# A change to a kernel

A Trainium2 kernel in Tile for eight cores. Each change is traced through the code before it is run; then its result is given, and at the end why.

## The inputs

The reference program's inputs, by name, type and shape, before any split over the cores:

~~~text
x: bfloat16 [8, 64, 128, 128]
L0_conv_w: bfloat16 [64, 64, 3, 3]
L0_conv_b: bfloat16 [64]
L1_conv_coef: bfloat16 [64, 8]
L1_conv_scale_base: bfloat16 [64]
L1_conv_scale_sp: bfloat16 [64]
L1_conv_bias: bfloat16 [64]
L2_conv_dw_w: bfloat16 [256, 1, 3, 3]
L2_conv_dw_b: bfloat16 [256]
L2_conv_pw_w: bfloat16 [256, 256, 1, 1]
L2_conv_pw_b: bfloat16 [256]
L2_conv_cv_w: bfloat16 [256, 256, 3, 3]
L2_conv_cv_b: bfloat16 [256]
L3_conv_embed_weight: bfloat16 [512, 64]
~~~

## The kernel

This version passes the check below. Parts that the changes do not touch are left out, as marked.

~~~python
import numpy as np
import ml_dtypes
import concourse.bass as bass
import concourse.tile as tile
from concourse import mybir
from concourse.libnrt import PhysicalAddress
from concourse.libnrt import logical_to_physical_core_id as l2p
from concourse.kernels.custom_comms.operand import get_peer_info
F = mybir.dt.float32
B = mybir.dt.bfloat16
H = mybir.dt.float16
I16 = mybir.dt.int16
I32 = mybir.dt.int32
U16 = mybir.dt.uint16
A = mybir.AluOpType
AF = mybir.ActivationFunctionType
AX = mybir.AxisListType.X
# ... lines 18 to 24 stand in the diff
    c = {}
    eye = np.eye(128, dtype=np.float32)
    p = np.arange(128)
    chA = 32 * (p // 64) + p % 32
    chB = 32 * (1 - p // 64) + p % 32
    par = (p // 32) % 2
    e64 = (p[:, None] % 64 == np.arange(64)[None, :]).astype(np.float32)
    c["grp"] = (chA[:, None] // 2 == chA[None, :] // 2).astype(np.float32) * 0.25
    c["grph"] = ((p % 64)[:, None] // 2 == (p % 64)[None, :] // 2).astype(np.float32) * 0.25
    k9 = np.arange(9)
    c["spl"] = np.broadcast_to(
        np.concatenate([(5.5 - k9) / 3.0, (k9 - 2.5) / 3.0,
                        np.array([2.5, 2, 1.5, 1, .5, 0, -.5, -1, -1.5, -2])]).astype(np.float32), (128, 28)).copy()
# ... lines 38 to 43 stand in the diff
        msk[p, kk, p % 32] = sg
    c["hmask"] = msk.astype(BF)
    c["rev"] = eye[::-1].astype(BF).copy()
    v = np.zeros((128, 4, 64), np.float32)
    a = np.arange(64)
# ... lines 49 to 53 left out
    c["idwt"] = v.astype(BF)
    s = np.zeros((128, 2, 64), np.float32)
    for i in range(2):
        s[p[par == i], i, chB[par == i]] = 1.0
    c["rsel"] = s.astype(BF)
    sel = np.zeros((128, 8, 64), np.float32)
    q = np.arange(64)
    for pb in range(8):
        sel[pb * 16 + q % 16, pb, q] = 1.0
    c["psel"] = sel.astype(np.float16)
    n = np.arange(512)
# ... lines 65 to 74 stand in the diff
    m[:, 2] = np.where(p % 64 == 0, BIG, 0.0)
    m[:, 3] = np.where(par == 0, 1.0, 0.0)
    c["msk"] = m
# ... lines 78 to 85 stand in the diff
            continue
# ... lines 87 to 92 stand in the diff
    if late:
        c.onb = p.tile([128, 128], B, name="onb")
        nc.gpsimd.memset(c.onb[:], 1.0)
    return c
def _gn(nc, grp, p, ps, st, eps_t, nm):
    g = ps.tile([128, 512], F, name="gnp", tag="small")
    nc.tensor.matmul(g[:, 0:2], lhsT=grp[:], rhs=st[:], start=True, stop=True)
# ... lines 100 to 102 left out
    nc.vector.tensor_tensor(v[:, 0:1], r[:, 0:1], r[:, 0:1], A.mult)
    nc.vector.tensor_tensor(v[:, 1:2], g[:, 1:2], v[:, 0:1], A.subtract)
    nc.vector.tensor_scalar(v[:, 1:2], v[:, 1:2], 0.0, 1e-5, A.max, A.add)
    nc.gpsimd.tensor_tensor(r[:, 1:2], v[:, 1:2], eps_t[:, 0:1], A.pow)
    nc.vector.scalar_tensor_tensor(r[:, 2:3], r[:, 0:1], -1.0, r[:, 1:2], A.mult, A.mult)
    return r
def _bn_to_st(nc, p, bn, nm):
    st = p.tile([128, 2], F, name="st_" + nm)
    mv = p.tile([128, 2], F, name="mv_" + nm)
    nc.vector.bn_aggr(mv[:], bn[:])
    nc.vector.tensor_copy(st[:, 0:1], mv[:, 0:1])
    nc.vector.scalar_tensor_tensor(st[:, 1:2], mv[:, 0:1], mv[:, 0:1], mv[:, 1:2], A.mult, A.add)
# ... lines 115 to 129 stand in the diff
    sc = p.tile([128, 3], F, name="l1sc")
    nc.vector.tensor_copy(sc[:], raw[:, 8:11])
    d = p.tile([128, 11], F, name="l1d")
    e = p.tile([128, 11], F, name="l1e")
    t9 = p.tile([128, 9], F, name="l1t")
    nc.vector.memset(d[:], 0.0)
    nc.vector.memset(e[:], 0.0)
    nc.vector.tensor_tensor(t9[:], cp[:, 1:10], cp[:, 0:9], A.subtract)
    nc.vector.tensor_scalar(d[:, 1:10], t9[:], 1.0 / 3.0, None, A.mult)
    nc.vector.tensor_tensor(e[:, 1:10], cp[:, 1:10], c.spl[:, 0:9], A.mult)
    nc.vector.tensor_tensor(t9[:], cp[:, 0:9], c.spl[:, 9:18], A.mult)
    nc.vector.tensor_tensor(e[:, 1:10], e[:, 1:10], t9[:], A.add)
    D = p.tile([128, 10], F, name="l1D")
    E = p.tile([128, 10], F, name="l1E")
# ... lines 144 to 149 left out
    w.cc = p.tile([128, 2], F, name="l1cc")
    t10 = p.tile([128, 10], F, name="l1t10")
    nc.vector.scalar_tensor_tensor(t10[:], wt[:, 0:10], 1.0, c.spl[:, 18:28], A.mult, A.mult, accum_out=w.cc[:, 0:1])
    nc.vector.scalar_tensor_tensor(t10[:], wt[:, 10:20], 1.0, c.spl[:, 18:28], A.mult, A.mult, accum_out=w.cc[:, 1:2])
    w.dg = p.tile([128, 21, 64], H, name="l1dg")
    for k in range(20):
        nc.vector.tensor_scalar(w.dg[:, k, :], c.e64h[:], wt[:, k:k + 1], None, A.mult)
    nc.vector.tensor_scalar(w.dg[:, 20, :], c.e64h[:], sc[:, 0:1], None, A.mult)
    swp = ps.tile([128, 512], F, name="swp", tag="small")
    e64f = p.tile([128, 64], F, name="e64f")
    nc.vector.tensor_copy(e64f[:], c.e64h[:])
    for r in range(2):
        nc.tensor.matmul(swp[64 - 64 * r:128 - 64 * r, 0:1], lhsT=e64f[64 * r:64 * r + 64, :],
                         rhs=w.cc[64 * r:64 * r + 64, 1:2], start=True, stop=True)
# ... lines 164 to 172 stand in the diff
        nc.sync.dma_start(out=dwr[b * 32:b * 32 + 32, :], in_=dwv[(1 - r) * 32:(1 - r) * 32 + 32, :])
# ... lines 174 to 186 stand in the diff
            cb = 1 - r if t == 0 else r
            src = ins["L2_conv_dw_b"][:].rearrange("(c k) -> c k", k=4)[cb * 32:cb * 32 + 32, 2 * t + kk:2 * t + kk + 1]
            nc.sync.dma_start(out=br[b * 32:b * 32 + 32, t:t + 1], in_=src)
        for kk in range(2):
            src = ins["L2_conv_cv_b"][:].rearrange("(c k) -> c k", k=4)[:, 2 * t + kk:2 * t + kk + 1]
            nc.sync.dma_start(out=br[kk * 64:kk * 64 + 64, 4 + t:5 + t], in_=src)
        nc.sync.dma_start(out=br[:, 2 + t:3 + t],
                          in_=ins["L2_conv_pw_b"][t * 128:t * 128 + 128].rearrange("(c o) -> c o", o=1))
    w.cv = p.tile([128, 12, 2, 2, 128], B, name="cvT")
# ... lines 196 to 218 stand in the diff
        w.pw = p.tile([128, 2, 2, 128], B, name="pwT")
        pst = ps.tile([128, 8, 128], B, name="pst", tag=tag, bufs=2)
        for kt in range(2):
            for mt in range(2):
                nc.tensor.transpose(pst[:, kt * 2 + mt, :],
                                    w.pwp[:, mt, kt, :, :, :].rearrange("p b k c -> p (b k c)"), c.idb[:])
        nc.vector.tensor_copy(w.pw[:].rearrange("p a b m -> p (a b) m"), pst[:, 0:4, :])
    def cv_w(mt):
        v = w.cvr[mt][:].rearrange("p i (r s) -> p r s i", s=3)
        t = w.wg[mt]
        sm = p.tile([128, 3, 256], F, name="wsum", tag="wsum", bufs=1)
        nc.vector.tensor_tensor(sm[:], v[:, :, 0, :], v[:, :, 2, :], A.add)
        nc.vector.tensor_tensor(t[:, :, 0, :], sm[:], v[:, :, 1, :], A.add)
        nc.vector.tensor_tensor(t[:, :, 1, :], sm[:], v[:, :, 1, :], A.subtract)
    def cv_t(ps, tag, part):
        mt, kt = part // 2, part % 2
        ks = slice(kt * 128, kt * 128 + 128)
        v = w.cvr[mt][:].rearrange("p i (r s) -> p r s i", s=3)
        for half in range(2):
# ... lines 238 to 250 left out
def _prep_l3(nc, c, p, stg, ps, ins):
    w = K()
    er = stg.tile([128, 4, 2, 64], B, name="er")
    for j in range(2):
        nc.sync.dma_start(out=er[:, :, j, :], in_=ins["L3_conv_embed_weight"][:, :].rearrange("(q n) c -> n q c", q=4))
    pe = ps.tile([128, 512], F, name="pe", tag="cvt", bufs=2)
# ... lines 257 to 259 left out
    w.tab = p.tile([128, 3, 512], B, name="etab")
# ... lines 261 to 263 left out
    nc.vector.tensor_copy(w.etf[:], w.tab[:, 1, :])
    w.esq = p.tile([128, 512], F, name="esq")
    nc.vector.scalar_tensor_tensor(w.esq[:], w.etf[:], -0.5, w.etf[:], A.mult, A.mult)
    w.one = p.tile([128, 128], F, name="onef")
# ... lines 268 to 276 stand in the diff
    s = xin[0].rearrange("c (r i) w -> i c r w", i=2)
    for k in range(4):
        for b in range(4):
            cb, i = b // 2, b % 2
# ... lines 281 to 391 stand in the diff
    P, M = PM
    with tc.tile_pool(name="l2w", bufs=1) as p:
        dws = p.tile([128, 2, 9, 64], B, name="dws")
        nc.vector.tensor_scalar(dws[:], w.dwm[:], gn[:, 1:2], None, A.mult)
        m2 = p.tile([128, 2], F, name="m2")
        nc.vector.tensor_scalar(m2[:, 0:1], gn[:, 0:1], 2.0, None, A.mult)
        for ap in (P[:, 0:1, :], P[:, 65:66, :], P[:, 1:65, 0:1], P[:, 1:65, 65:66]):
            nc.scalar.activation(ap, ap, AF.Identity, bias=m2[:, 0:1], scale=0.0)
        tb = p.tile([128, 2], F, name="tb")
        tbb = p.tile([128, 2], B, name="tbb")
        ws = p.tile([128, 1], F, name="ws")
        nc.vector.tensor_reduce(ws[:], w.dwf[:, 0:9], AX, A.add)
# ... lines 404 to 408 left out
        ub = p.tile([128, 2], F, name="ub")
# ... lines 410 to 424 left out
        with tc.tile_pool(name="l2p1", bufs=1, space=PSUM) as ps:
# ... lines 426 to 431 left out
            def dw(ch):
                ds = [ps.tile([128, 512], F, name="pd", tag="d", bufs=4) for t in range(2)]
                hs = (slice(0, 64), slice(64, 128))
                k = 0
                for dh in range(3):
                    for dc in range(3):
                        for t, r, d in ((0, 0, 0), (0, 1, 1), (1, 0, 1), (1, 1, 0)):
                            src = (P, M)[t]
                            nc.tensor.matmul(ds[t][hs[d], :], lhsT=dws[hs[r], t, dc * 3 + dh, :],
                                             rhs=src[hs[r], ch * 8 + dh:ch * 8 + dh + 8, dc:dc + 64],
                                             start=(k == 0), stop=(k == 8))
                        k += 1
# ... lines 444 to 453 stand in the diff
                for mt in range(2):
                    d = ps.tile([128, 512], F, name="pu", tag="u", bufs=2)
                    for kt in range(2):
# ... lines 457 to 466 stand in the diff
                if prev is not None:
                    pw(ch - 1, prev)
                    vt(4 * ch - 5 if ch > 1 else 0, 4 * ch - 1)
                prev = cur
                if ch < 2:
                    w.cv_w(ch)
                elif ch < 6:
                    w.cv_t(ps, "cvt", ch - 2)
            pw(7, prev)
            vt(27, 32)
            prep3(p, ps)
        with tc.tile_pool(name="l2p2", bufs=1, space=PSUM) as ps:
            xv = x[:].rearrange("p (r j q) -> p r q j", q=64, j=2)
            x3v = x3[:].rearrange("p (r i q j) -> p i r q j", i=2, q=64, j=2)
            def conv(g):
                ys = []
                for mt in range(2):
# ... lines 484 to 494 left out
                    nc.scalar.copy(s1[:], m[1][:])
                    ya = p.tile([128, 512], F, name="ya", tag="ya", bufs=2)
                    yb = p.tile([128, 512], F, name="yb", tag="yb", bufs=2)
                    nc.vector.tensor_tensor(ya[:], m[2][:], s1[:], A.add)
                    nc.vector.tensor_tensor(yb[:], s1[:], m[2][:], A.subtract)
                    nc.vector.tensor_tensor(ya[:], m[0][:], ya[:], A.add)
                    nc.vector.tensor_tensor(yb[:], yb[:], m[3][:], A.subtract)
                    y = p.tile([128, 8, 2, 64], B, name="y", tag="y%d" % mt, bufs=4)
                    for par, src in ((0, ya), (1, yb)):
                        nc.scalar.activation(y[:, :, par, :], src[:].rearrange("p (a q) -> p a q", q=64), AF.Gelu,
                                             bias=w.b[:, 4 + mt:5 + mt])
                    ys.append(y)
# ... lines 507 to 533 stand in the diff
            idwt(1, (y0, y2))
# ... lines 535 to 540 stand in the diff
        nc.vector.tensor_scalar(sm[:], w.one[:], gn[:, 2:3], None, A.mult)
# ... lines 542 to 564 stand in the diff
        bf = p.tile([128, 512], F, name="bf")
        bh = p.tile([128, 512], B, name="bh")
        br = p.tile([128, 512], B, name="br3")
        nc.scalar.activation(bf[:], pc[:], AF.Copy, scale=S[:, 0:1])
# ... lines 569 to 610 stand in the diff
                for pb in range(8):
                    nc.tensor.matmul(piv[h * 64:h * 64 + 64, pb, 0:n], lhsT=c.psel[:, pb, :], rhs=kh[:, h, 0:n],
                                     start=True, stop=True)
            ix = p.tile([128, 48], U16, name="ix", tag="ix", bufs=2)
            if n < 6:
                nc.vector.memset(ix[:], 0)
            nc.vector.tensor_copy(ix[:, 0:n * 8], pi[:, 0:n * 8])
            m = n * 128 if n == 6 else n * 128 + 4
            q = p.tile([128, 768], B, name="qv", tag="qv", bufs=2)
            nc.gpsimd.indirect_copy(q[:, 0:m], w.tab[:, 1, :], ix[:, 0:(m + 15) // 16], i_know_this_is_slow=True)
# ... lines 621 to 631 stand in the diff
    with tc.tile_pool(name="keep", bufs=1) as kp:
        with tc.tile_pool(name="mid", bufs=1) as mp:
# ... lines 634 to 659 stand in the diff
            bn3 = rpool.tile([128, 16, 6], F, name="bn3")
            am3 = rpool.tile([128, 8], F, name="am3")
            with tc.tile_pool(name="g2p", bufs=1, space=PSUM) as ps, tc.tile_pool(name="stg", bufs=1) as sp:
                gn2 = _gn(nc, c.grp, kp, ps, st2, mh, "b")
                w2.pw_t(ps, "wt")
            if dbg is not None and "x2" in dbg:
                nc.sync.dma_start(out=dbg["x2"][:, :], in_=x[:])
            w3 = K()
            _l2(tc, nc, c, w2, x, gn2, (P, M), x3, bn3, am3, lambda p, ps: w3.__dict__.update(
                _prep_l3(nc, c, kp, p, ps, ins).__dict__))
        if dbg is not None and "x3" in dbg:
            nc.sync.dma_start(out=dbg["x3"][:, :], in_=x3[:])
        with tc.tile_pool(name="g3p", bufs=1, space=PSUM) as ps:
            gn3 = _gn(nc, c.grph, kp, ps, _bn_to_st(nc, kp, bn3, "c"), mh, "c")
        def store(q, r0, r1, src, t0, t1):
            n = (t1 - t0) * 128
            d = out[r0:r1].rearrange("r c (h r2) w -> h c r (r2 w)", h=2)
            for h in range(2):
                q.dma_start(out=d[h][:, :, t0 * 128:t1 * 128], in_=src[h * 64:h * 64 + 64, :, 0:n])
        if single:
            _l3(tc, nc, c, w3, x3, gn3, am3, lambda g, x4, t0, t1: store(nc.sync, 0, 1, x4, t0, t1))
            rp.__exit__(None, None, None)
# ... lines 682 to 688 stand in the diff
                    n = (t1 - t0) * 128
                    for arm in tc.SwitchCoreId([mybir.EngineType.Pool, mybir.EngineType.SP]):
                        rank = arm.logical % 8
                        nl = arm.logical % 128
                        mk = lambda r: PhysicalAddress.from_phys(l2p(nl - nl % 8 + r, arm.node_id_4),
                                                                 node_id=arm.node_id_4)
# ... lines 695 to 701 stand in the diff
                                cc.wait_entry_barrier(synchronizes=laps)
# ... lines 703 to 709 stand in the diff
    body(tc, ins, outs)
~~~

## The check

Each version is built for the chip and then run in the instruction-level simulator with its race detector on. The run must end, and the outputs must be finite and agree with the reference within bounds. A version can fail by a data race, a semaphore race, a deadlock, NaN or inf, wrong values, a read of memory that it has not written, or a refusal by the build. The simulator fills memory that was never written with NaN and refuses most reads of bytes that still belong to an earlier tile. Tile gives a tile its slot at its first write; tiles of one tag take their slots in the order in which the code first writes them, while other ready work may be reordered; a deadlock over slots is found when the kernel is built. The race detector takes semaphore waits and drains, with what follows from them, as order. Queue order serves between TensorE's matmuls and transposes, except in the row-tile case below; on another engine it does not order a compute instruction's write after an earlier compute instruction's read, whatever the distance. It also counts as data races, when nothing orders them, two engines on one PSUM bank and 32-partition quadrant, reads included; two matmuls from different row tiles of one tiling mode into one bank and quadrant; and two Pool instructions in which different Q7 cores both read or both write the same 16 partitions, the cores being counted from each operand's start partition. A wait on an engine's compute instruction covers its earlier compute instructions. Most reads of SBUF or PSUM bytes last written under another tensor's name are refused, padding included.

## Change 1, to the kernel above

~~~diff
--- before.py
+++ after.py
@@ -18,7 +18,7 @@
 PSUM = bass.MemoryType.PSUM
 MAGIC = 12582912.0
 BF = ml_dtypes.bfloat16
-BIG = 1.5 * 2.0 ** 32
+BIG = 1.5 * 2.0 ** 26
 def input_shard_spec():
     return {"x": (("core_a", "core_b", "hbm"), None, None, None)}
 def _consts():
@@ -38,6 +38,7 @@
     c["e64h"] = e64.astype(np.float16)
     c["e64b"] = e64.astype(BF)
     c["idb"] = eye.astype(BF)
+    c["selc"] = np.stack([(np.arange(64)[:, None] == q[None, :]) for q in (chA, chB)], 1).astype(BF)
     msk = np.zeros((128, 2, 32), np.float32)
     for kk in range(2):
         sg = np.where((kk == 1) & (par == 1), -0.5, 0.5)
@@ -65,10 +66,12 @@
     rows = np.zeros((128, 512), np.float32)
     rows[p % 64 == 0] = -BIG
     rows2 = np.zeros((128, 512), np.float32)
-    rows2[p % 64 == 0] = (n // 256) * 256
-    rows2[p % 64 == 1] = n % 256
+    rows2[p % 64 == 0] = n // 64
     c["unb"] = rows.astype(BF)
     c["iot"] = rows2.astype(BF)
+    c["io64"] = np.broadcast_to(np.arange(64).astype(np.float32), (128, 64)).copy()
+    c["hsel"] = (p[:, None] // 64 == np.arange(2)[None, :]).astype(BF)
+    c["idf"] = eye
     m = np.zeros((128, 4), np.float32)
     m[:, 0] = np.where(p % 64 == 2, -1.0, 0.0)
     m[:, 1] = np.where((p % 64 == 1) | (p % 64 == 2), 1.0, 0.0)
@@ -78,8 +81,8 @@
     return c
 class K:
     pass
-FIRST = ("grp", "spl", "e64h", "e64b", "msk")
-def _load_consts(nc, p, late, c=None):
+FIRST = ("selc", "grp", "spl", "e64h", "e64b", "msk")
+def _load_consts(nc, p, late, c=None, gate=None):
     c = c or K()
     for n, arr in _consts().items():
         if (n not in FIRST) != bool(late):
@@ -87,6 +90,8 @@
         dt = {np.dtype(np.float32): F, np.dtype(BF): B, np.dtype(np.float16): H}[arr.dtype]
         t = p.tile(list(arr.shape), dt, name="c_" + n)
         d = nc.inline_tensor(arr, name="cd_" + n)
+        if gate is not None:
+            gate(t[:, 0, 0:1] if arr.ndim == 3 else t[:, 0:1])
         src = d[:, :, :] if arr.ndim == 3 else d[:, :]
         nc.sync.dma_start(out=t[:], in_=src)
         setattr(c, n, t)
@@ -115,15 +120,15 @@
     return st
 def _prep_l1(nc, c, p, ps, ins):
     w = K()
-    raw = p.tile([128, 12], B, name="l1raw")
-    for b in range(4):
-        q = slice(b * 32, b * 32 + 32)
-        cs = slice((b // 2) * 32, (b // 2) * 32 + 32)
-        nc.gpsimd.dma_start(out=raw[q, 0:8], in_=ins["L1_conv_coef"][cs, :])
-        for j, n in enumerate(("scale_base", "scale_sp")):
-            nc.gpsimd.dma_start(out=raw[q, 8 + j:9 + j], in_=ins["L1_conv_" + n][cs].rearrange("(c o) -> c o", o=1))
-        cs = slice((1 - b // 2) * 32, (1 - b // 2) * 32 + 32)
-        nc.gpsimd.dma_start(out=raw[q, 10:11], in_=ins["L1_conv_bias"][cs].rearrange("(c o) -> c o", o=1))
+    raw64 = p.tile([64, 12], B, name="l1raw")
+    nc.gpsimd.dma_start(out=raw64[:, 0:8], in_=ins["L1_conv_coef"][:, :])
+    for j, n in enumerate(("scale_base", "scale_sp", "bias")):
+        nc.gpsimd.dma_start(out=raw64[:, 8 + j:9 + j], in_=ins["L1_conv_" + n][:].rearrange("(c o) -> c o", o=1))
+    rp = ps.tile([128, 512], F, name="rawp", tag="small")
+    nc.tensor.matmul(rp[:, 0:10], lhsT=c.selc[:, 0, :], rhs=raw64[:, 0:10], start=True, stop=True)
+    nc.tensor.matmul(rp[:, 10:11], lhsT=c.selc[:, 1, :], rhs=raw64[:, 10:11], start=True, stop=True)
+    raw = p.tile([128, 11], F, name="l1rawf")
+    nc.vector.tensor_copy(raw[:], rp[:, 0:11])
     cp = p.tile([128, 10], F, name="l1cp")
     nc.vector.memset(cp[:], 0.0)
     nc.vector.tensor_copy(cp[:, 1:9], raw[:, 0:8])
@@ -164,9 +169,10 @@
     w.co = p.tile([128, 1], F, name="l1co")
     nc.vector.tensor_tensor(w.co[:], swp[:, 0:1], sc[:, 2:3], A.add)
     return w
-def _prep_l2(nc, c, p, ps, ins):
+def _prep_l2(nc, c, p, ps, ins, gate):
     w = K()
     dwr = p.tile([128, 36], B, name="dwr")
+    gate(dwr[:, 0:1])
     dwv = ins["L2_conv_dw_w"][:, :, :, :].rearrange("(c k) o h w -> c (k o h w)", k=4)
     for b in range(4):
         r = b // 2
@@ -174,13 +180,16 @@
     w.cvr = []
     for mt in range(2):
         cvr = p.tile([128, 256, 9], B, name="cvr%d" % mt)
+        gate(cvr[:, 0, 0:1])
         for kk in range(2):
             src = ins["L2_conv_cv_w"][:, :, :, :].rearrange("(c k) i h w -> k c i (h w)", k=4)[2 * mt + kk]
             nc.sync.dma_start(out=cvr[kk * 64:kk * 64 + 64, :, :], in_=src)
         w.cvr.append(cvr)
     pwr = p.tile([128, 2, 256], B, name="pwr")
+    gate(pwr[:, 0, 0:1])
     nc.sync.dma_start(out=pwr[:], in_=ins["L2_conv_pw_w"][:, :, :, :].rearrange("(t o) i h w -> o t (i h w)", t=2))
     br = p.tile([128, 6], B, name="br")
+    gate(br[:, 0:1])
     for t in range(2):
         for b in range(4):
             r, kk = b // 2, b % 2
@@ -196,23 +205,23 @@
     w.wg = [p.tile([128, 3, 2, 256], B, name="wg%d" % m) for m in range(2)]
     def finish():
         w.dwf = p.tile([128, 36], F, name="dwf")
-        nc.gpsimd.tensor_copy(w.dwf[:], dwr[:])
+        nc.vector.tensor_copy(w.dwf[:], dwr[:])
         w.dwm = p.tile([128, 2, 9, 64], B, name="dwm")
         for t in range(2):
             for kk in range(2):
                 k = 2 * t + kk
-                nc.gpsimd.tensor_tensor(w.dwm[:, t, :, kk * 32:kk * 32 + 32],
+                nc.vector.tensor_tensor(w.dwm[:, t, :, kk * 32:kk * 32 + 32],
                                         c.hmask[:, kk, :].unsqueeze(1).to_broadcast([128, 9, 32]),
                                         dwr[:, k * 9:k * 9 + 9].unsqueeze(2).to_broadcast([128, 9, 32]), A.mult)
         w.b = p.tile([128, 6], F, name="l2b")
-        nc.gpsimd.tensor_copy(w.b[:], br[:])
+        nc.vector.tensor_copy(w.b[:], br[:])
         pwp = p.tile([128, 2, 2, 2, 2, 32], B, name="pwp")
         v = pwr[:].rearrange("p t (cb c kt k) -> p t kt cb k c", cb=2, kt=2, k=2)
         for t in range(2):
             for kt in range(2):
                 for cb in range(2):
                     d = 1 - cb if kt == 0 else cb
-                    nc.gpsimd.tensor_copy(pwp[:, t, kt, d, :, :], v[:, t, kt, cb, :, :])
+                    nc.vector.tensor_copy(pwp[:, t, kt, d, :, :], v[:, t, kt, cb, :, :])
         w.pwp = pwp
     w.finish = finish
     def pw_t(ps, tag):
@@ -268,9 +277,13 @@
     nc.vector.memset(w.one[:], 1.0)
     pq = ps.tile([128, 512], F, name="pq", tag="cvt", bufs=2)
     nc.tensor.matmul(pq[:], lhsT=w.one[0:64, :], rhs=w.esq[0:64, :], start=True, stop=True)
-    w.em = p.tile([128, 2], F, name="em")
+    w.em = p.tile([128, 3], F, name="em")
+    w.half = p.tile([128, 3], F, name="half")
+    nc.vector.memset(w.half[:], 0.5)
     nc.vector.tensor_reduce(w.em[:, 0:1], pq[:], AX, A.min)
-    nc.vector.tensor_scalar(w.em[:, 0:1], w.em[:, 0:1], -2.0, None, A.mult)
+    nc.vector.tensor_scalar(w.em[:, 0:1], w.em[:, 0:1], -2.0, 1e-30, A.mult, A.max)
+    nc.gpsimd.tensor_tensor(w.em[:, 1:2], w.em[:, 0:1], w.half[:, 0:1], A.pow)
+    nc.vector.tensor_scalar(w.em[:, 2:3], w.em[:, 0:1], 0.5, 1e-30, A.mult, A.add)
     return w
 def _load_x(nc, x, xin):
     v = x[:].rearrange("p (r w) -> p r w", w=128)
@@ -281,111 +294,139 @@
             q = nc.sync if b % 2 == 0 else nc.scalar
             q.dma_start(out=v[b * 32:b * 32 + 32, k * 16:k * 16 + 16, :],
                         in_=s[i][cb * 32:cb * 32 + 32, k * 16:k * 16 + 16, :])
-def _l1(tc, nc, c, w, x, gn, PM, st2):
+def _l1(tc, nc, c, w, x, gn, PM, st2, side_work):
     P, M = PM
-    N = 2048
+    N = 1024
     with tc.tile_pool(name="l1w", bufs=1) as p, tc.tile_pool(name="l1p", bufs=1, space=PSUM) as ps:
         aff = p.tile([128, 2], F, name="aff")
         nc.vector.tensor_scalar(aff[:, 0:1], gn[:, 1:2], 1.25, None, A.mult)
         nc.vector.tensor_scalar(aff[:, 1:2], gn[:, 2:3], 1.25, 0.25, A.mult, A.add)
         acc = p.tile([128, 2, 8], F, name="acc")
         T = lambda n, b=1: p.tile([128, N], H, name=n, tag=n, bufs=b)
-        def chain(g0, ng):
-            e = K()
-            e.n = n = ng * 1024
-            xs = x[:, g0 * 1024:g0 * 1024 + n]
-            e.xA = T("xA", 2)
-            nc.scalar.activation(e.xA[:, 0:n], xs, AF.Identity, bias=aff[:, 1:2], scale=aff[:, 0:1])
-            ni = p.tile([128, N], I16, name="ni", tag="ni", bufs=1)
-            nc.scalar.activation(ni[:, 0:n], xs, AF.Identity, bias=aff[:, 1:2], scale=aff[:, 0:1])
-            wq = T("wq")
-            nc.vector.tensor_tensor(wq[:, 0:n], e.xA[:, 0:n], ni[:, 0:n], A.subtract)
-            r = T("r")
-            nc.scalar.activation(r[:, 0:n], wq[:, 0:n], AF.Abs, scale=2.0)
-            nc.vector.tensor_scalar(r[:, 0:n], r[:, 0:n], 1.0, None, A.subtract)
-            nc.vector.tensor_tensor(r[:, 0:n], wq[:, 0:n], r[:, 0:n], A.mult)
-            e.ZA = T("ZA")
-            nc.vector.tensor_tensor(e.ZA[:, 0:n], e.xA[:, 0:n], r[:, 0:n], A.subtract)
-            e.ZB = T("ZB")
-            nc.vector.tensor_tensor(e.ZB[:, 0:n], e.xA[:, 0:n], r[:, 0:n], A.add)
-            e.sil = T("sil", 2)
-            nc.scalar.activation(e.sil[:, 0:n], xs, AF.Silu, bias=gn[:, 2:3], scale=gn[:, 1:2])
-            return e
-        def planes(e):
+        hs = (slice(0, 64), slice(64, 128))
+        E = [K() for _ in range(8)]
+        def affine(e, ch):
+            e.xs = x[:, ch * N:ch * N + N]
+            e.xA = T("xA", 5)
+            nc.scalar.activation(e.xA[:], e.xs, AF.Identity, bias=aff[:, 1:2], scale=aff[:, 0:1])
+            e.ni = p.tile([128, N], I16, name="ni", tag="ni", bufs=2)
+            nc.scalar.activation(e.ni[:], e.xs, AF.Identity, bias=aff[:, 1:2], scale=aff[:, 0:1])
+        def frac(e):
+            e.wq = T("wq", 3)
+            nc.vector.tensor_tensor(e.wq[:], e.xA[:], e.ni[:], A.subtract)
+            e.r = T("r", 3)
+            nc.scalar.activation(e.r[:], e.wq[:], AF.Abs, scale=2.0)
+        def chain(e):
+            r = e.r
+            nc.vector.tensor_scalar(r[:], r[:], 1.0, None, A.subtract)
+            nc.vector.tensor_tensor(r[:], e.wq[:], r[:], A.mult)
+            e.ZA = T("ZA", 2)
+            nc.vector.tensor_tensor(e.ZA[:], e.xA[:], r[:], A.subtract)
+            e.ZB = T("ZB", 2)
+            nc.vector.tensor_tensor(e.ZB[:], e.xA[:], r[:], A.add)
             e.pl = []
-            for k in range(10):
-                t = p.tile([128, N], H, name="pl", tag="pl", bufs=17)
+        def silu(e):
+            e.sil = T("sil", 4)
+            nc.scalar.activation(e.sil[:], e.xs, AF.Silu, bias=gn[:, 2:3], scale=gn[:, 1:2])
+        def planes(e, k0, k1):
+            for k in range(k0, k1):
+                t = p.tile([128, N], H, name="pl", tag="pl", bufs=26)
                 m = k // 2 - 2
                 if k % 2 == 0:
-                    nc.vector.tensor_scalar(t[:, 0:e.n], e.ZA[:, 0:e.n], m - .5, m + .5, A.max, A.min)
+                    nc.vector.tensor_scalar(t[:], e.ZA[:], m - .5, m + .5, A.max, A.min)
                 else:
-                    nc.vector.tensor_scalar(t[:, 0:e.n], e.ZB[:, 0:e.n], float(m), m + 1.0, A.max, A.min)
+                    nc.vector.tensor_scalar(t[:], e.ZB[:], float(m), m + 1.0, A.max, A.min)
                 e.pl.append(t)
-        def mm(e, gi, g):
-            q = K()
-            o = g * 1024
-            q.pa = ps.tile([128, 2, 512], F, name="pa", tag="pa", bufs=2)
-            q.pb = ps.tile([128, 2, 512], F, name="pb", tag="pb", bufs=2)
-            q.gi = gi
-            gx = q.gi * 1024
-            hs = (slice(0, 64), slice(64, 128))
-            for k in range(10):
+        def mm(e, k0, k1):
+            if k0 == 0:
+                e.pa = ps.tile([128, 2, 512], F, name="pa", tag="pa", bufs=2)
+                e.pb = ps.tile([128, 2, 512], F, name="pb", tag="pb", bufs=2)
+            for k in range(k0, k1):
                 for s in range(2):
-                    cs = slice(o + s * 512, o + s * 512 + 512)
+                    cs = slice(s * 512, s * 512 + 512)
                     for r, d in ((0, 0), (1, 1), (0, 1), (1, 0)):
                         if r == d:
-                            nc.tensor.matmul(q.pa[hs[d], s, :], lhsT=w.dg[hs[r], k, :], rhs=e.pl[k][hs[r], cs],
+                            nc.tensor.matmul(e.pa[hs[d], s, :], lhsT=w.dg[hs[r], k, :], rhs=e.pl[k][hs[r], cs],
                                              start=(k == 0), stop=(k == 9))
                         else:
-                            nc.tensor.matmul(q.pb[hs[d], s, :], lhsT=w.dg[hs[r], 10 + k, :], rhs=e.pl[k][hs[r], cs],
+                            nc.tensor.matmul(e.pb[hs[d], s, :], lhsT=w.dg[hs[r], 10 + k, :], rhs=e.pl[k][hs[r], cs],
                                              start=(k == 0), stop=False)
+        def rest(e):
             for s in range(2):
-                cs = slice(o + s * 512, o + s * 512 + 512)
+                cs = slice(s * 512, s * 512 + 512)
                 for r in range(2):
-                    nc.tensor.matmul(q.pb[hs[1 - r], s, :], lhsT=w.dg[hs[r], 20, :], rhs=e.sil[hs[r], cs],
+                    nc.tensor.matmul(e.pb[hs[1 - r], s, :], lhsT=w.dg[hs[r], 20, :], rhs=e.sil[hs[r], cs],
                                      start=False, stop=False)
                 for r in range(2):
-                    nc.tensor.matmul(q.pb[hs[1 - r], s, :], lhsT=c.e64b[hs[r], :],
-                                     rhs=x[hs[r], gx + s * 512:gx + s * 512 + 512], start=False, stop=False)
-            ta = p.tile([128, 1024], H, name="ta", tag="ta", bufs=2)
-            nc.scalar.activation(ta[:], q.pa[:].rearrange("p s f -> p (s f)"), AF.Identity, bias=w.cc[:, 0:1])
-            q.tm = p.tile([128, 1024], H, name="tm", tag="tm", bufs=2)
-            nc.vector.tensor_tensor(q.tm[:], ta[:], e.xA[:, o:o + 1024], A.mult)
-            return q
-        def fin(q):
-            hs = (slice(0, 64), slice(64, 128))
+                    nc.tensor.matmul(e.pb[hs[1 - r], s, :], lhsT=c.e64b[hs[r], :], rhs=e.xs[hs[r], cs],
+                                     start=False, stop=False)
+        def slope(e):
+            e.ta = T("ta", 2)
+            nc.scalar.activation(e.ta[:], e.pa[:].rearrange("p s f -> p (s f)"), AF.Identity, bias=w.cc[:, 0:1])
+        def tmul(e):
+            e.tm = T("tm", 2)
+            nc.vector.tensor_tensor(e.tm[:], e.ta[:], e.xA[:], A.mult)
+        def tadd(e):
             for s in range(2):
                 for r in range(2):
-                    nc.tensor.matmul(q.pb[hs[1 - r], s, :], lhsT=c.e64h[hs[r], :],
-                                     rhs=q.tm[hs[r], s * 512:s * 512 + 512], start=False, stop=True)
-            gi = q.gi
-            xo = x[:, gi * 1024:gi * 1024 + 1024]
+                    nc.tensor.matmul(e.pb[hs[1 - r], s, :], lhsT=c.e64h[hs[r], :],
+                                     rhs=e.tm[hs[r], s * 512:s * 512 + 512], start=False, stop=True)
+        def evac(e, gi):
+            xo = e.xs
             nc.scalar.activation(xo.rearrange("p (r j q) -> p r q j", j=2, q=64),
-                                 q.pb[:].rearrange("p s (r q j) -> p (s r) q j", q=64, j=2), AF.Identity,
+                                 e.pb[:].rearrange("p s (r q j) -> p (s r) q j", q=64, j=2), AF.Identity,
                                  bias=w.co[:, 0:1], accum_out=acc[:, 0, gi:gi + 1])
             jk = p.tile([128, 1024], B, name="jk", tag="jk", bufs=1)
             nc.scalar.activation(jk[:], xo, AF.Square, accum_out=acc[:, 1, gi:gi + 1])
-            xv = xo.rearrange("p (r j q) -> p r j q", q=64, j=2)
+        def cols(e, gi):
+            xv = e.xs.rearrange("p (r j q) -> p r j q", q=64, j=2)
             rs = slice(1 + gi * 8, 9 + gi * 8)
             nc.vector.tensor_tensor(P[:, rs, 1:65], xv[:, :, 0, :], xv[:, :, 1, :], A.add)
             nc.vector.tensor_tensor(M[:, rs, 1:65], xv[:, :, 0, :], xv[:, :, 1, :], A.subtract)
-        sizes = (1, 2, 2, 2, 1)
-        starts = (0, 1, 3, 5, 7)
-        nxt = chain(0, 1)
-        planes(nxt)
-        pend = None
-        for ch in range(5):
-            e = nxt
-            for g in range(sizes[ch]):
-                if ch < 4 and g == 0:
-                    nxt = chain(starts[ch + 1], sizes[ch + 1])
-                if ch < 4 and g == sizes[ch] - 1:
-                    planes(nxt)
-                q = mm(e, starts[ch] + g, g)
-                if pend is not None:
-                    fin(pend)
-                pend = q
-        fin(pend)
+        ET = mybir.EngineType
+        with tc.manual_schedule(engines={ET.PE, ET.DVE, ET.Activation}):
+            affine(E[0], 0)
+            frac(E[0])
+            affine(E[1], 1)
+            silu(E[0])
+            frac(E[1])
+            chain(E[0])
+            planes(E[0], 0, 10)
+            silu(E[1])
+            affine(E[2], 2)
+            chain(E[1])
+            frac(E[2])
+            for t in range(9):
+                cur = E[t] if t < 8 else None
+                old = E[t - 1] if t > 0 else None
+                if old is not None:
+                    slope(old)
+                if t + 1 < 8:
+                    planes(E[t + 1], 0, 3)
+                if old is not None:
+                    tmul(old)
+                if cur is not None:
+                    mm(cur, 0, 6)
+                if old is not None:
+                    tadd(old)
+                if cur is not None:
+                    mm(cur, 6, 10)
+                    rest(cur)
+                if t + 3 < 8:
+                    affine(E[t + 3], t + 3)
+                if t + 1 < 8:
+                    planes(E[t + 1], 3, 10)
+                if old is not None:
+                    evac(old, t - 1)
+                if t + 2 < 8:
+                    chain(E[t + 2])
+                    silu(E[t + 2])
+                if t + 3 < 8:
+                    frac(E[t + 3])
+                if old is not None:
+                    cols(old, t - 1)
+                if t == 6:
+                    side_work()
         nc.vector.tensor_reduce(st2[:], acc[:], AX, A.add)
         nc.vector.tensor_scalar(st2[:], st2[:], 1.0 / 8192.0, None, A.mult)
 def _l2(tc, nc, c, w, x, gn, PM, x3, bn3, am3, prep3):
@@ -444,10 +485,7 @@
                 ts = []
                 for t in range(2):
                     tt = p.tile([128, 512], B, name="tt", tag="tt%d" % t, bufs=2)
-                    if t == 0:
-                        nc.vector.tensor_copy(tt[:], ds[t][:])
-                    else:
-                        nc.scalar.copy(tt[:], ds[t][:])
+                    nc.scalar.copy(tt[:], ds[t][:])
                     ts.append(tt)
                 return ts
             def pw(ch, ts):
@@ -457,10 +495,7 @@
                         nc.tensor.matmul(d[:], lhsT=w.pw[:, kt, mt, :], rhs=ts[kt][:], start=(kt == 0), stop=(kt == 1))
                     o = u[mt][:, 1 + ch * 8:9 + ch * 8, 1:65]
                     i = d[:].rearrange("p (r q) -> p r q", q=64)
-                    if mt == 0:
-                        nc.vector.tensor_scalar(o, i, ub[:, mt:mt + 1], None, A.add)
-                    else:
-                        nc.scalar.activation(o, i, AF.Identity, bias=ub[:, mt:mt + 1])
+                    nc.scalar.activation(o, i, AF.Identity, bias=ub[:, mt:mt + 1])
             prev = None
             for ch in range(8):
                 cur = dw(ch)
@@ -507,27 +542,31 @@
                 return ys
             def idwt(k, yy):
                 o2 = (k % 2) * 512
+                sq = p.tile([128, 4, 512], B, name="sq", tag="sq", bufs=2)
                 for i in range(2):
-                    d = ps.tile([128, 2, 512], F, name="po", tag="o%d" % i)
                     for j in range(2):
+                        d = ps.tile([128, 512], F, name="po", tag="o", bufs=3)
                         for st in range(3):
                             for h in range(2):
                                 ch = k + 4 * h
-                                o = d[h * 64:h * 64 + 64, j, :]
+                                o = d[h * 64:h * 64 + 64, :]
                                 if st == 0:
                                     nc.tensor.matmul(o, lhsT=c.rsel[:, i, :], rhs=xv[:, ch * 8:ch * 8 + 8, :, j],
                                                      start=True, stop=False)
                                 else:
-                                    nc.tensor.matmul(o, lhsT=c.idwt[:, i + 2 * j * (st - 1), :], rhs=yy[h][st - 1][:].rearrange("p a b q -> p (a b q)")[:, o2:o2 + 512],
+                                    nc.tensor.matmul(o, lhsT=c.idwt[:, i + 2 * j * (st - 1), :],
+                                                     rhs=yy[h][st - 1][:].rearrange("p a b q -> p (a b q)")[:, o2:o2 + 512],
                                                      start=False, stop=(st == 2))
-                    nc.scalar.copy(x3v[:, i, k * 8:k * 8 + 8, :, :], d[:].rearrange("p j (r q) -> p r q j", q=64))
+                        nc.scalar.copy(x3v[:, i, k * 8:k * 8 + 8, :, j], d[:].rearrange("p (r q) -> p r q", q=64))
+                        nc.scalar.activation(sq[:, 2 * i + j, :], d[:], AF.Square)
                 for s in range(4):
                     o = k * 2048 + s * 512
                     nc.vector.bn_stats(bn3[:, k * 4 + s, :], x3[:, o:o + 512])
-                jk = p.tile([128, 2048], B, name="jk3", tag="jk3")
-                xs = x3[:, k * 2048:k * 2048 + 2048]
-                nc.vector.tensor_scalar(jk[:], xs, 1.0, None, A.mult, A.max, accum_out=am3[:, k:k + 1])
-                nc.vector.tensor_scalar(jk[:], xs, -1.0, None, A.mult, A.max, accum_out=am3[:, 4 + k:5 + k])
+                for b in range(16):
+                    nc.tensor.matmul(sx[:, k * 32 + 2 * b:k * 32 + 2 * b + 2],
+                                     lhsT=sq[:].rearrange("p a f -> p (a f)")[:, b * 128:b * 128 + 128], rhs=c.hsel[:],
+                                     start=True, stop=True)
+            sx = ps.tile([128, 128], F, name="sx", tag="sx")
             y0, y2 = conv(0), conv(2)
             y1 = conv(1)
             idwt(0, (y0, y2))
@@ -535,6 +574,7 @@
             y3 = conv(3)
             idwt(2, (y1, y3))
             idwt(3, (y1, y3))
+            nc.vector.tensor_reduce(am3[:, 0:1], sx[:], AX, A.max)
 def _l3(tc, nc, c, w, x3, gn, am3, emit):
     with tc.tile_pool(name="l3w", bufs=1) as p, tc.tile_pool(name="l3p", bufs=1, space=PSUM) as ps:
         sm = p.tile([128, 128], F, name="smb")
@@ -542,23 +582,22 @@
         pc = ps.tile([128, 512], F, name="pcst", tag="small", bufs=2)
         nc.tensor.matmul(pc[:], lhsT=sm[0:64, :], rhs=w.etf[0:64, :], start=True, stop=False)
         nc.tensor.matmul(pc[:], lhsT=w.one[0:64, :], rhs=w.esq[0:64, :], start=False, stop=True)
-        a2 = p.tile([128, 4], F, name="a2")
-        nc.vector.tensor_reduce(a2[:, 0:1], am3[:], AX, A.max)
-        nc.vector.tensor_tensor(a2[:, 0:1], a2[:, 0:1], gn[:, 1:2], A.mult)
-        nc.vector.tensor_tensor(a2[:, 0:1], a2[:, 0:1], a2[:, 0:1], A.mult)
-        nc.vector.tensor_tensor(a2[:, 1:2], gn[:, 2:3], gn[:, 2:3], A.mult)
+        dg = p.tile([128, 2, 128], F, name="dg3")
+        nc.vector.tensor_scalar(dg[:, 0, :], c.idf[:], am3[:, 0:1], None, A.mult)
+        nc.vector.tensor_scalar(dg[:, 1, :], c.idf[:], gn[:, 1:2], None, A.mult)
+        a2 = p.tile([128, 8], F, name="a2")
+        nc.vector.tensor_tensor(a2[:, 0:1], gn[:, 2:3], gn[:, 2:3], A.mult)
         pg = ps.tile([128, 512], F, name="pg", tag="small", bufs=2)
-        nc.tensor.matmul(pg[:, 0:2], lhsT=w.one[:], rhs=a2[:, 0:2], start=True, stop=True)
-        nc.vector.tensor_scalar(a2[:, 2:4], pg[:, 0:2], w.em[:, 0:1], None, A.mult)
-        half = p.tile([128, 2], F, name="half")
-        nc.vector.memset(half[:], 0.5)
-        nc.gpsimd.tensor_tensor(a2[:, 0:2], a2[:, 2:4], half[:], A.pow)
-        nc.vector.tensor_tensor(a2[:, 0:1], a2[:, 0:1], a2[:, 1:2], A.add)
-        nc.vector.scalar_tensor_tensor(a2[:, 0:1], w.em[:, 0:1], 0.5, a2[:, 0:1], A.mult, A.add)
-        nc.vector.tensor_scalar(a2[:, 0:1], a2[:, 0:1], 1e-30, None, A.max)
-        nc.vector.reciprocal(a2[:, 1:2], a2[:, 0:1])
+        nc.tensor.matmul(pg[:, 0:256], lhsT=w.one[:], rhs=dg[:].rearrange("p a f -> p (a f)"), start=True, stop=True)
+        nc.tensor.matmul(pg[:, 256:257], lhsT=w.one[:], rhs=a2[:, 0:1], start=True, stop=True)
+        nc.vector.tensor_reduce(a2[:, 1:3], pg[:, 0:256].rearrange("p (a f) -> p a f", a=2), AX, A.max)
+        nc.vector.tensor_copy(a2[:, 3:4], pg[:, 256:257])
+        nc.gpsimd.tensor_tensor(a2[:, 4:7], a2[:, 1:4], w.half[:], A.pow)
+        nc.vector.scalar_tensor_tensor(a2[:, 7:8], a2[:, 4:5], a2[:, 2:3], a2[:, 6:7], A.mult, A.add)
+        nc.vector.scalar_tensor_tensor(a2[:, 7:8], a2[:, 7:8], w.em[:, 1:2], w.em[:, 2:3], A.mult, A.add)
+        nc.vector.reciprocal(a2[:, 0:1], a2[:, 7:8])
         S = p.tile([128, 2], F, name="qS")
-        nc.vector.tensor_scalar(S[:, 0:1], a2[:, 1:2], 15000.0 * 512.0, None, A.mult)
+        nc.vector.tensor_scalar(S[:, 0:1], a2[:, 0:1], 3900.0 * 8.0, None, A.mult)
         nc.vector.tensor_tensor(S[:, 1:2], S[:, 0:1], gn[:, 1:2], A.mult)
         es = p.tile([128, 512], B, name="es")
         nc.vector.tensor_scalar(es[:], w.tab[:, 1, :], S[:, 1:2], None, A.mult)
@@ -569,42 +608,53 @@
         nc.vector.tensor_copy(bh[:], bf[:])
         nc.vector.scalar_tensor_tensor(bf[:], bh[:], c.msk[:, 0:1], bf[:], A.mult, A.add)
         nc.vector.tensor_scalar(br[:], bf[:], c.msk[:, 1:2], c.msk[:, 2:3], A.mult, A.add)
-        keys = p.tile([128, 64, 2], F, name="keys")
-        kf = keys[:].rearrange("p t h -> p (t h)")
         bounds = [(g * 6, min(64, g * 6 + 6)) for g in range(11)]
-        tiles = {}
+        qis = {}
         def score(t):
-            os = []
-            for h in range(2):
-                u, z = divmod(2 * t + h, 3)
-                if z == 0:
-                    tiles[u] = ps.tile([128, 3, 512], F, name="psc", tag="sc", bufs=2)
-                os.append(tiles[u][:, z, :])
+            d = ps.tile([128, 2, 512], F, name="psc", tag="sc", bufs=3)
+            if t % 6 == 0:
+                qis[t // 6] = p.tile([128, 12, 512], I16, name="qi", tag="qi", bufs=2)
+            os = (d[:, 0, :], d[:, 1, :])
             for step in range(4):
                 for h in range(2):
                     q = slice(64 * h, 64 * h + 64)
                     if step == 0:
-                        nc.tensor.matmul(os[h], lhsT=c.onb[q, :], rhs=br[q, :], start=True, stop=False)
+                        nc.tensor.matmul(os[h], lhsT=x3[q, t * 128:t * 128 + 128], rhs=es[q, :], start=True, stop=False)
                     elif step == 1:
-                        nc.tensor.matmul(os[h], lhsT=x3[q, t * 128:t * 128 + 128], rhs=es[q, :], start=False, stop=False)
+                        nc.tensor.matmul(os[h], lhsT=c.onb[q, :], rhs=br[q, :], start=False, stop=False)
                     elif step == 2:
                         nc.tensor.matmul(os[h], lhsT=c.onb[q, :], rhs=c.unb[q, :], start=False, stop=False)
                     else:
                         nc.tensor.matmul(os[h], lhsT=c.onb[q, :], rhs=c.iot[q, :], start=False, stop=True)
-            for h in range(2):
-                idx = 2 * t + h
-                if idx % 3 == 2 or idx == 127:
-                    u = idx // 3
-                    n = idx % 3 + 1
-                    nc.vector.tensor_reduce(kf[:, 3 * u:3 * u + n], tiles[u][:, 0:n, :], AX, A.max)
+            z = 2 * (t % 6)
+            nc.scalar.copy(qis[t // 6][:, z:z + 2, :], d[:])
+        kk = {}
+        def fold(g):
+            t0, t1 = bounds[g]
+            n = t1 - t0
+            q = qis[g]
+            m = 2 * n
+            f1 = p.tile([128, 12, 256], I16, name="f1", tag="f1", bufs=1)
+            f2 = p.tile([128, 12, 128], I16, name="f2", tag="f2", bufs=1)
+            f3 = p.tile([128, 12, 64], I16, name="f3", tag="f3", bufs=1)
+            f4 = p.tile([128, 12, 64], F, name="f4", tag="f4", bufs=1)
+            nc.vector.tensor_tensor(f1[:, 0:m, :], q[:, 0:m, 0:256], q[:, 0:m, 256:512], A.max)
+            nc.vector.tensor_tensor(f2[:, 0:m, :], f1[:, 0:m, 0:128], f1[:, 0:m, 128:256], A.max)
+            nc.vector.tensor_tensor(f3[:, 0:m, :], f2[:, 0:m, 0:64], f2[:, 0:m, 64:128], A.max)
+            nc.vector.scalar_tensor_tensor(f4[:, 0:m, :], f3[:, 0:m, :], 64.0,
+                                           c.io64[:].unsqueeze(1).to_broadcast([128, m, 64]), A.mult, A.add)
+            keys = p.tile([128, 12], F, name="keys", tag="keys", bufs=2)
+            nc.vector.tensor_reduce(keys[:, 0:m], f4[:, 0:m, :], AX, A.max)
+            ki = p.tile([128, 2, 6], I32, name="ki", tag="ki", bufs=2)
+            kh = p.tile([128, 2, 6], H, name="kh", tag="kh", bufs=2)
+            nc.vector.tensor_copy(ki[:, :, 0:n], keys[:, 0:2 * n].rearrange("p (t h) -> p h t", h=2))
+            nc.vector.tensor_scalar(ki[:, :, 0:n], ki[:, :, 0:n], 511, None, A.bitwise_and)
+            nc.vector.tensor_copy(kh[:, :, 0:n], ki[:, :, 0:n])
+            kk[g] = kh
         def select(g):
             t0, t1 = bounds[g]
             n = t1 - t0
-            ki = p.tile([128, 2, 6], I32, name="ki", tag="ki", bufs=2)
-            kh = p.tile([128, 2, 6], H, name="kh", tag="kh", bufs=2)
-            nc.vector.tensor_copy(ki[:, :, 0:n], keys[:, t0:t1, :].rearrange("p t h -> p h t"))
-            nc.vector.tensor_scalar(ki[:, :, 0:n], ki[:, :, 0:n], 511, None, A.bitwise_and)
-            nc.vector.tensor_copy(kh[:, :, 0:n], ki[:, :, 0:n])
+            kh = kk[g]
             pi = ps.tile([128, 512], F, name="pidx", tag="small", bufs=2)
             piv = pi[:, 0:48].rearrange("p (t b) -> p b t", b=8)
             for h in range(2):
@@ -621,11 +671,17 @@
             x4 = p.tile([128, 1, 768], B, name="x4", tag="x4", bufs=3)
             nc.gpsimd.tensor_tensor(x4[:, 0, 0:n * 128], x3[:, t0 * 128:t1 * 128], q[:, 0:n * 128], A.add)
             emit(g, x4, t0, t1)
-        for t in range(64):
-            score(t)
-            if t >= 7 and (t - 7) % 6 == 0:
-                select((t - 7) // 6)
-        select(10)
+        ET = mybir.EngineType
+        with tc.manual_schedule(engines={ET.PE, ET.DVE, ET.Activation}):
+            for t in range(64):
+                score(t)
+                if t % 6 == 5:
+                    fold(t // 6)
+                if t >= 13 and (t - 13) % 6 == 0:
+                    select((t - 13) // 6)
+            fold(10)
+            select(9)
+            select(10)
 def body(tc, ins, outs, dbg=None, single=False):
     nc = tc.nc
     out = outs[0]
@@ -634,26 +690,27 @@
             x = mp.tile([128, 8192], B, name="x")
             c = _load_consts(nc, kp, 0)
             _load_x(nc, x, ins["x"])
-            _load_consts(nc, kp, 1, c)
+            def gate(t):
+                nc.gpsimd.tensor_copy(t, x[:, 8190:8190 + t.shape[1]])
+            _load_consts(nc, kp, 1, c, gate)
             mh = kp.tile([128, 1], F, name="mh")
             nc.gpsimd.memset(mh[:], -0.5)
             P = mp.tile([128, 66, 66], B, name="P")
             M = mp.tile([128, 66, 66], B, name="M")
             with tc.tile_pool(name="prep", bufs=2, space=PSUM) as ps:
-                w1 = _prep_l1(nc, c, mp, ps, ins)
-                w2 = _prep_l2(nc, c, mp, ps, ins)
                 bn = mp.tile([128, 16, 6], F, name="bn")
                 for s in range(16):
                     nc.vector.bn_stats(bn[:, s, :], x[:, s * 512:s * 512 + 512])
                 gn1 = _gn(nc, c.grp, kp, ps, _bn_to_st(nc, kp, bn, "a"), mh, "a")
+                w1 = _prep_l1(nc, c, mp, ps, ins)
+                w2 = _prep_l2(nc, c, mp, ps, ins, gate)
                 for t in (P, M):
                     nc.gpsimd.memset(t[:, 0:1, :], 0.0)
                     nc.gpsimd.memset(t[:, 65:66, :], 0.0)
                     nc.gpsimd.memset(t[:, 1:65, 0:1], 0.0)
                     nc.gpsimd.memset(t[:, 1:65, 65:66], 0.0)
             st2 = kp.tile([128, 2], F, name="st2")
-            w2.finish()
-            _l1(tc, nc, c, w1, x, gn1, (P, M), st2)
+            _l1(tc, nc, c, w1, x, gn1, (P, M), st2, w2.finish)
             rp = tc.tile_pool(name="x3p", bufs=1, side="right")
             rpool = rp.__enter__()
             x3 = rpool.tile([128, 8192], B, name="x3")
@@ -682,7 +739,7 @@
             return
         with tc.tile_pool(name="landp", bufs=1) as lp:
             NG = 11
-            land = [lp.tile([128, 8, 768 if g < 10 else 512], B, name="land%d" % g) for g in range(NG)]
+            land = [lp.tile([128, 7, 768 if g < 10 else 512], B, name="land%d" % g) for g in range(NG)]
             laps = [l[:] for l in land]
             with tc.collective(replica_groups=[list(range(8))], shared_outs=laps, sems=NG) as cc:
                 def emit(g, x4, t0, t1):
@@ -695,7 +752,7 @@
                         dst = mk(0)
                         if rank != 0:
                             pi = get_peer_info(arm.pa, dst)
-                            cc.remote_dma(land[g][:, rank, :], x4[:, 0, 0:n], remote_sem=cc.sems[g], pid=dst.pnc,
+                            cc.remote_dma(land[g][:, rank - 1, :], x4[:, 0, 0:n], remote_sem=cc.sems[g], pid=dst.pnc,
                                           routing_id=dst.rid, dma_engine_mask=pi.peer_dma_mask)
                         else:
                             if g == 0:
@@ -703,7 +760,7 @@
                             tot = sum(bin(get_peer_info(mk(r), arm.pa).peer_dma_mask).count("1") for r in range(1, 8))
                             store(nc.sync, 0, 1, x4, t0, t1)
                             cc.wait_inc(cc.sems[g], tot, acquire=[laps[g]])
-                            store(nc.sync, 1, 8, land[g][:, 1:8, :], t0, t1)
+                            store(nc.sync, 1, 8, land[g][:, :, :], t0, t1)
                 _l3(tc, nc, c, w3, x3, gn3, am3, emit)
         rp.__exit__(None, None, None)
 def kernel(tc, ins, outs):
~~~

### Trace

1. Hunks in order.
 - `BIG` becomes 1.5·2^26.
 - New constants `selc`, `io64`, `hsel`, `idf`; `iot` row 0 now holds n//64.
 - `_load_consts` gains `gate`, a Pool write ahead of each late load.
 - `_prep_l1` loads `raw64` [64,12] and spreads it by two matmuls into `rp` (tag small).
 - `_prep_l2` gates five raw tiles; `finish` moves from Pool to DVE.
 - `_prep_l3`: `em` is [128,3], `half` is new.
 - `_l1`: 1024-column chunks under `manual_schedule`, new `bufs`.
 - `_l2`: evacuations move to ScalarE; tags `o` (3) and `sx`; `am3` is now a maximum of squared norms.
 - `_l3`: new bound, scale 3900·8, `qi`, `fold`, later `select`.
 - `body`: order of preparation, `land` with 7 rows, index `rank - 1`.

2. Are the new constants written before they are read? `selc` stacks two [64,128] masks on axis 1, giving [64,2,128]; it is in `FIRST`, so no gate touches its 64 partitions. `rp[:, 0:10]` takes K=64, M=128, N=10 from `raw64[:, 0:10]`, all written by the DMAs (0:8, 8, 9, 10). Column 10 uses `selc[:, 1, :]`, that is `chB`, matching the old `(1 - b // 2) * 32`. Two `start=True` groups share the bank, but the Trainium skill's PSUM page says that the flag clears bits and not data, and neither group accumulates later. `raw` is [128,11], and `raw[:, 8:11]` stays in range.

3. Does the gate read or write anything unsafe? `t[:, 0, 0:1]` and `t[:, 0:1]` are [128,1], so the source is `x[:, 8190:8191]`, loaded by `_load_x` before. Pool touches SBUF only, with both operands from partition 0. The following DMA overwrites the column; that is a tracked write after write on the same tile.

4. L1 slots, by hand. At trip t the order is slope(t-1), planes(t+1, 0..2), tmul(t-1), mm(t,0..5), tadd(t-1), mm(t,6..9), rest(t), affine(t+3), planes(t+1, 3..9), evac(t-1), chain(t+2), silu(t+2), frac(t+3), cols(t-1).
 - `xA`, 5: affine(t+3) takes the slot of t-2, whose last reader tmul(t-2) was in trip t-1.
 - `ni`, 2: the slot of t+1, read by frac(t+1) in trip t-2.
 - `wq`, `r`, 3: frac(t+3) takes slot t, read by chain(t) in trip t-2. At t=0, frac(3) follows chain(0).
 - `ZA`, `ZB`, 2: chain(t+2) takes slot t, read by planes(t) in trip t-1.
 - `sil`, 4: silu(t+2) takes t-2, read by rest(t-2).
 - `pl`, 26: the last of planes(t+1) is number 10t+19 and takes number 10t-7, plane 3 of chunk t-1, read by mm(t-1).
 - `pa`, `pb`, 2 of two banks each: 8 banks; mm(t) takes t-2, released by slope and evac in trip t-1.
 No slot waits on a later instruction.

5. Can the three fixed queues wait in a ring? In trip 3, TensorE runs mm(3,0..5), whose planes DVE made in trip 2; tadd(2) waits for tmul(2), which waits for slope(2), first on ScalarE in the trip. evac(2) waits for tadd(2); ScalarE's affine(6) ahead of it has free slots. DVE's sub in frac(6) waits for affine(6), earlier on ScalarE; cols(2) waits for evac(2). At t=8 only slope, tmul, tadd, evac and cols of chunk 7 run. The ring does not close.

6. Is `x` overwritten too soon? evac(t-1) writes chunk t-1 only, after rest(t-1) and silu(t-1) read it. Each `pb` half is written by one row tile: r=0 goes to partitions 64..127 and r=1 to 0..63. `side_work` at t=6 runs DVE copies from SBUF tiles already loaded. It takes tiles from `mp` with `l1w` open; `_prep_l3` similarly takes tiles from `kp` inside `l2w`.

7. PSUM of `l2p2`: `o0` and `o1` used 2 banks each. Now `o` uses 3×1 and `sx` 1: again 4. `sx` columns run k·32+2b to k·32+2b+1; the last trip, k=3 and b=15, ends at 128. lhsT is [128,128] bf16, and `hsel` [128,2] gives one squared norm per half. All 128 columns are written before `tensor_reduce`. `am3[:, 0:1]` is the only column written and the only one read.

8. The new bound: `idf` times `am3` is a diagonal; ones times it puts all 128 maxima on each partition, so the reduce gives the global maximum. `dg[:, 1, :]` gives the maximum of gn[:,1]; column 256 gives the sum of squared shifts. `half` [128,3] matches `a2[:, 1:4]`, and `pow` reads SBUF only. The result is |x|·rstd+|shift|, then times |e| plus e²/2: an upper bound. Scores reach at most 31200; bf16 rounding of about one percent leaves them under 32767 with 7 added.

9. Does the key decode? BIG lies between 2^26 and 2^27, where fp32 steps by 8. After step 1 the sum is a multiple of 8; `unb` removes BIG exactly; `iot` adds 0..7. The int16 value is 8s + n//64. The folds pair n with n+256, n+128 and n+64, preserving n%64. f4 = 512s + n, about two million, exact in fp32; the mask 511 returns n, for negative s too. The old step was 1/15000 of a bound made of per-channel maxima; the new one is 1/3900 of a norm bound several times smaller, so resolution is comparable.

10. L3 slots. `sc` 3×2 banks plus `small` 2 is 8. qi(g+2) starts at t=6g+12, after fold(g) at 6g+5. kh(g+2) is written at 6g+17, after select(g) at 6g+13. After the loop, fold(10) takes kh(8)'s slot, select(8) having run at t=61. Group 10 has m=8, written at z=0..7. Each half's row tile writes its own bank, and ScalarE copies after both.

11. Space in L3: land 7·8192·2 = 114688; x3 and bn3 about 16800; qi 24576; folds 13824; qv and x4 7680; the other l3w tiles about 7 KiB; keep about 15.5 KiB. That is near 200000 of about 212,800 bytes. `land` rows 0..6 hold ranks 1..7 and feed `store(1, 8)`, seven rows.

12. `emit` now traces its core switch inside `manual_schedule`, but on Pool and SP, which are outside the named engines; the printed lines show no conflict. The riskiest new access is the reuse of `pl` with 26 slots, closed by mm(t-1) standing earlier in TensorE's order than anything that waits on those planes. Second is the int16 range, closed by the norm bound. No fault stands; the forecast is a pass, with doubt left on the tolerance and on the builder's handling of the manual order.

Verdict before the run: it passes the check (chance of passing: 75 in 100).

### Result

The version passed the check.

## Why change 1 passed

A near version was refused by the build:

~~~text
ValueError: Not enough space for pool "l3w" with 52.0625 kb per partition, max_allocated=0 in MemoryType.SB. There was 48.1875 kb per partition left
Pool allocated at kernel.py:649
~~~

From that version to this one (the hunks that bear on the fault; 3 others are left out):

~~~diff
--- before.py
+++ after.py
@@ -750,5 +740,5 @@
         with tc.tile_pool(name="landp", bufs=1) as lp:
             NG = 11
-            land = [lp.tile([128, 8, 768 if g < 10 else 512], B, name="land%d" % g) for g in range(NG)]
+            land = [lp.tile([128, 7, 768 if g < 10 else 512], B, name="land%d" % g) for g in range(NG)]
             laps = [l[:] for l in land]
             with tc.collective(replica_groups=[list(range(8))], shared_outs=laps, sems=NG) as cc:
@@ -763,5 +753,5 @@
                         if rank != 0:
                             pi = get_peer_info(arm.pa, dst)
-                            cc.remote_dma(land[g][:, rank, :], x4[:, 0, 0:n], remote_sem=cc.sems[g], pid=dst.pnc,
+                            cc.remote_dma(land[g][:, rank - 1, :], x4[:, 0, 0:n], remote_sem=cc.sems[g], pid=dst.pnc,
                                           routing_id=dst.rid, dma_engine_mask=pi.peer_dma_mask)
                         else:
@@ -771,5 +761,5 @@
                             store(nc.sync, 0, 1, x4, t0, t1)
                             cc.wait_inc(cc.sems[g], tot, acquire=[laps[g]])
-                            store(nc.sync, 1, 8, land[g][:, 1:8, :], t0, t1)
+                            store(nc.sync, 1, 8, land[g][:, :, :], t0, t1)
                 _l3(tc, nc, c, w3, x3, gn3, am3, emit)
         rp.__exit__(None, None, None)
~~~

The near version failed for want of SBUF, with `landp` and `l3w` open together. The rule is the message's: a pool must fit in what is left per partition. The near version's "l3w" needed 52.0625 KiB with 48.1875 KiB left, so it was short by 3.875 KiB.

One row of `land` per rank costs (10·768 + 512)·2 = 16384 bytes, or 16 KiB. Eight rows took 128 KiB; the line `lp.tile([128, 7, 768 if g < 10 else 512], B, ...)` takes 112 KiB. The hunks shown touch no tile of `l3w`. Its tiles as printed for the version that passed, each rounded up to 32 bytes per partition, add up to 53312 bytes, which is the same 52.0625 KiB. If the hunks left out change nothing in the other open pools, 48.1875 + 16 = 64.1875 KiB are left for it, a margin of 12.125 KiB.

The removed row carried nothing. Rank 0 never sends, and it stores its own part by `store(nc.sync, 0, 1, x4, t0, t1)`. Ranks 1 to 7 now write rows 0 to 6 through `land[g][:, rank - 1, :]`, and `store(nc.sync, 1, 8, land[g][:, :, :], t0, t1)` reads exactly those seven. All three lines have to change together.

On a chip. No chip run of this version is shown, and a pass in the simulator leaves that open.

The trace in hindsight. The forecast was right. Step 11 decided it: land at 114688 bytes, qi 24576, folds 13824, and qv with x4 7680 all recount correctly. With its "about 7 KiB" for the rest, l3w comes to 52 KiB, against the message's 52.0625.

The "keep about 15.5 KiB" of step 11 rested partly on tiles in left-out lines, and the "several times smaller" bound of step 9 was a guess.

The result settles two doubts of step 12 for this build and simulator: the tolerance, and the builder's handling of the manual order.

To carry over. When a change adds buffers to a pool opened beside a large landing buffer, add both up in bytes per partition; when a landing row is dropped, check that the sender's index and the receiver's slice move with it.
